# A change to a kernel

A Trainium2 kernel in raw Bass. Each change is traced through the code before it is run; then its result is given, and at the end why.

## The inputs

From the reference program:

~~~python
kernel_name = 'mk_sandwich_d1_jaxref_r4_3895c6'
_drawn_inputs = setup_inputs
def setup_inputs(seed: int=0):
    np.random.seed(seed)
    _w = jnp.asarray
    def _L0_attn_setup():
        import jax, jax.numpy as jnp
        import numpy as np
        import math
        B, S, D = (4, 512, 256)
        H = 16
        HD = D // H
        DL = 64
        LAMBDA_DECAY = 0.01
        key = jax.random.key(seed)
        ks = jax.random.split(key, 8)
        sc = lambda fan_in: 1.0 / math.sqrt(fan_in)
        return {'x': jax.random.normal(ks[0], (B, S, D), dtype=jnp.float32), 'W_q': jax.random.normal(ks[1], (D, D), dtype=jnp.float32) * sc(D), 'W_k': jax.random.normal(ks[2], (D, D), dtype=jnp.float32) * sc(D), 'W_v': jax.random.normal(ks[3], (D, D), dtype=jnp.float32) * sc(D), 'W_o': jax.random.normal(ks[4], (D, D), dtype=jnp.float32) * sc(D), 'W_down_kv': jax.random.normal(ks[5], (D, DL), dtype=jnp.float32) * sc(D), 'W_up_k': jax.random.normal(ks[6], (DL, D), dtype=jnp.float32) * sc(DL), 'W_up_v': jax.random.normal(ks[7], (DL, D), dtype=jnp.float32) * sc(DL)}
    _L0_attn_in = _L0_attn_setup()
    def _L0_ffn_setup():
        import jax, jax.numpy as jnp
        import numpy as np
        HIDDEN = 256
        N_ROUTED = 16
        N_SHARED = 2
        TOP_K = 2
        MID_R = HIDDEN // 4
        MID_S = HIDDEN // 2
        key = jax.random.key(seed)
        ks = jax.random.split(key, 8)
        s = 0.02
        return {'x': jax.random.normal(ks[0], (2, 256, HIDDEN), dtype=jnp.float32), 'router_w': jax.random.normal(ks[1], (HIDDEN, N_ROUTED), dtype=jnp.float32) * s, 'wg_r': jax.random.normal(ks[2], (N_ROUTED, HIDDEN, MID_R), dtype=jnp.float32) * s, 'wu_r': jax.random.normal(ks[3], (N_ROUTED, HIDDEN, MID_R), dtype=jnp.float32) * s, 'wd_r': jax.random.normal(ks[4], (N_ROUTED, MID_R, HIDDEN), dtype=jnp.float32) * s, 'wg_s': jax.random.normal(ks[5], (N_SHARED, HIDDEN, MID_S), dtype=jnp.float32) * s, 'wu_s': jax.random.normal(ks[6], (N_SHARED, HIDDEN, MID_S), dtype=jnp.float32) * s, 'wd_s': jax.random.normal(ks[7], (N_SHARED, MID_S, HIDDEN), dtype=jnp.float32) * s}
    _L0_ffn_in = _L0_ffn_setup()
    _d = {'L0_attn_x': _L0_attn_in['x'], 'L0_attn_W_q': _L0_attn_in['W_q'], 'L0_attn_W_k': _L0_attn_in['W_k'], 'L0_attn_W_v': _L0_attn_in['W_v'], 'L0_attn_W_o': _L0_attn_in['W_o'], 'L0_attn_W_down_kv': _L0_attn_in['W_down_kv'], 'L0_attn_W_up_k': _L0_attn_in['W_up_k'], 'L0_attn_W_up_v': _L0_attn_in['W_up_v'], 'L0_ffn_router_w': _L0_ffn_in['router_w'], 'L0_ffn_wg_r': _L0_ffn_in['wg_r'], 'L0_ffn_wu_r': _L0_ffn_in['wu_r'], 'L0_ffn_wd_r': _L0_ffn_in['wd_r'], 'L0_ffn_wg_s': _L0_ffn_in['wg_s'], 'L0_ffn_wu_s': _L0_ffn_in['wu_s'], 'L0_ffn_wd_s': _L0_ffn_in['wd_s']}
    _x0 = _d['L0_attn_x']
    _d['L0_attn_x'] = jax.random.normal(jax.random.fold_in(jax.random.key(seed), 1), (2, 2048, 256), dtype=_x0.dtype)
    del _x0
    return _d
def setup_inputs(seed=0):
    import zlib
    import numpy as np
    out = dict(_drawn_inputs(seed))
    spreads = {}
    factors = {}
    for name, (base, spread) in spreads.items():
        noise = np.random.default_rng([zlib.crc32(name.encode()), seed]).standard_normal(out[name].shape)
        drawn = base * np.exp(spread * noise) if base else spread * noise
        out[name] = jnp.asarray(drawn.astype(out[name].dtype))
    for name, factor in factors.items():
        out[name] = (out[name] * factor).astype(out[name].dtype)
    return out
~~~

## The kernel

This version passes the check below. Parts that the changes do not touch are left out, as marked.

~~~python
import numpy as np
import concourse.bass as bass
from concourse import mybir
from contextlib import ExitStack
F32 = mybir.dt.float32
U32 = mybir.dt.uint32
I32 = mybir.dt.int32
BF16 = mybir.dt.bfloat16
F32R = mybir.dt.float32r
ALU = mybir.AluOpType
ACT = mybir.ActivationFunctionType
AX = mybir.AxisListType
P = 128
B, S, D = 2, 2048, 256
T = B * S
H, HD = 16, 16
# ... lines 17 to 20 left out
KT = S // P
CH = 512
QC = S // CH
CT = CH // P
NB = T // CH
NE, MR = 16, 64
NSH, MS = 2, 128
HT = (NSH * MS + NE * MR) // P
EPT = P // MR
LN_EPS = 1e-5
TOP_EPS = 1e-9
SAFE = 60.0
STACK_ROWS = 6 * HD
STACK_DMAS = 12
TILE_ROWS = 4 * HD
HALVES_DMAS = 16
BF16_ONES = float(np.array([0x3F803F80], np.uint32).view(np.float32)[0])
PRIME = 2
FLAGS = 936
def aligned(at):
    return (at + 31) // 32 * 32
def emit(nc, io):
    ctx = ExitStack()
    with ctx:
        sb = lambda n, s, d=F32: ctx.enter_context(nc.sbuf_tensor(n, s, d))
        given = []
        def sem(n):
            given.append(nc.alloc_semaphore(n))
            return given[-1]
        ident = sb("ident", [P, P])
        small = sb("small", [P, 2096])
        xT = sb("xT", [P, KD, T])
        V_all = sb("V_all", [P, B * H, KT, HD])
        decay = sb("decay", [P, 2, S])
        w_qk = sb("w_qk", [P, 2, KD, D])
        w_unit = sb("w_unit", [P, 2, KD, P])
        stack_at = aligned(nc.sbuf_base)
        stack = sb("stack", [P, 2, 4, S], BF16)
        part = sb("part", [P, 2, 2, 3, CH], BF16)
        work_at = aligned(nc.sbuf_base)
        work = sb("work", [P, 17408])
        K_st = nc.alloc_sbuf_tensor_at("K_st", [P, 2, 2, S], F32R, offset=stack_at)
        Q_st = nc.alloc_sbuf_tensor_at("Q_st", [P, 2, 2, S // 2], F32R, offset=work_at + 4 * 3 * S)
        ps = ctx.enter_context(nc.psum_tensor("ps", [P, 8, CH], F32))
        dram = lambda n, s: nc.dram_tensor(n, s, F32, kind="Internal").ap()
        attn_dram = dram("attn_dram", [T, D])
        halves_dram = nc.dram_tensor("halves_dram", [4, 2, B * H, HD, S], F32, kind="Internal").ap()
        parts_dram = nc.dram_tensor("parts_dram", [4, 3, B * H, HD, S], BF16, kind="Internal").ap()
        common = dict(nc=nc, io=io, sem=sem, ident=ident, xT=xT, V_all=V_all, decay=decay, small=small,
                      w_qk=w_qk, w_unit=w_unit, stack=stack, part=part, work=work, ps=ps,
                      attn_dram=attn_dram, parts_dram=parts_dram, halves_dram=halves_dram, K_st=K_st, Q_st=Q_st)
        prologue(**common)
        layer(**common, attend=attention)
        flags = small[:, FLAGS:FLAGS + B * H // 2 + 1].bitcast(I32)
        beyond = nc.values_load(flags[0:1, 0:1], min_val=0, max_val=1)
        with nc.If(beyond == 1):
            nc.all_engine_barrier()
            nc.clear_and_free_semaphores(given)
            nc.all_engine_barrier()
            common["sem"] = lambda n: nc.alloc_semaphore("s_" + n)
            prologue_shifted(**common)
            layer(**common, attend=attention_shifted)
def carve(t, at, *shape):
    n = int(np.prod(shape))
    v = t[:, at:at + n]
    names = "abcd"[:len(shape)]
    if len(shape) > 1:
        v = v.rearrange(f"p ({' '.join(names)}) -> p {' '.join(names)}", **{k: s for k, s in zip(names[1:], shape[1:])})
    return v
def diagonal_masks(small):
    return carve(small, 1840, P), carve(small, 1968, P)
def chunk_at(c):
    return slice(c * CH, (c + 1) * CH) if isinstance(c, int) else bass.ds(c * CH, CH)
def store_parts(sp, parts_dram, part, rows, cols, which, done):
    for a in range(2):
        dst = parts_dram[2 * which + a].rearrange("i h d s -> i (h d) s")[:, rows, cols]
        sp.dma_start(dst.rearrange("i r s -> r i s"), part[:, which, a]).then_inc(done, 16)
def load_stack(sp, stack, parts_dram, m, par, done):
    for kind in range(4):
        src = parts_dram[kind].rearrange("i h d s -> i (h d) s")[:, bass.ds(m * HD, HD)]
        for pt, row, count in ((0, 0, 3), (1, 3, 2), (2, 5, 1)):
# ... lines 102 to 109 stand in the diff
def load_halves(sp, K_st, Q_st, halves_dram, m, par, done):
    for a in range(2):
        keys = halves_dram[2 + a].rearrange("i h d s -> i (h d) s")[:, bass.ds(m * HD, HD)]
        queries = halves_dram[a].rearrange("i h d s -> i (h d) s")[:, bass.ds(m * HD, HD)]
        for g in range(2):
            for i in range(2):
                at = g * TILE_ROWS + 2 * HD * i
                src = keys[i:i + 1].to_broadcast([2, HD, S])
                sp.dma_start(K_st[at:at + 2 * HD, par, a, :].bitcast(F32), src).then_inc(done, 16)
                src = queries[:, :, g * (S // 2):(g + 1) * (S // 2)]
                sp.dma_start(Q_st[at:at + 2 * HD, par, a, :].bitcast(F32), src).then_inc(done, 16)
def prologue(nc, io, sem, ident, xT, V_all, decay, small, w_qk, w_unit, K_st, Q_st, work, ps, halves_dram, **_):
    w_k = carve(work, 0, KD, D)
    w_v = carve(work, 512, KD, D)
    w_q = carve(work, 1024, KD, D)
    w_kv = carve(work, 1536, KD, D)
    w_kvT = carve(work, 2048, KD, D)
    w_dn = carve(work, 2560, KD, LAT)
    w_uk = carve(work, 2688, D)
    w_uv = carve(work, 2944, D)
    w_cT = carve(work, 3200, D)
    w_veff = carve(work, 3456, KD, D)
    xin = carve(work, 4096, 4, CT, D)
    xn = carve(work, 8192, 2, CT, D)
    bn = carve(small, 0, NB, CT, 6)
    mv = carve(small, 192, NB, CT, 2)
    ve = carve(small, 256, NB, CT)
    rs = carve(small, 288, NB, CT)
    mhalf = carve(small, 320, CT)
    neg_mean = carve(small, 324, NB, CT)
    shift = carve(small, 356, NB, CT)
    bound = carve(small, 928, 2)
    bound_new = carve(small, 930, 2)
    split = carve(work, 12288, 2, CH)
    part = carve(work, 13312, 2, 2, 2, CH)
    ident_in, w_in, dec_in = sem("ident_in"), sem("w_in"), sem("dec_in")
    x_in = [sem(f"x_in{i}") for i in range(4)]
    kv_sum, kvT_ps, kvT_sb = sem("kv_sum"), sem("kvT_ps"), sem("kvT_sb")
    cT_ps, cT_sb, eff_ps, eff_sb = sem("cT_ps"), sem("cT_sb"), sem("eff_ps"), sem("eff_sb")
    stats, aggr, var_eps, rstd, xn_ready = sem("stats"), sem("aggr"), sem("var_eps"), sem("rstd"), sem("xn_ready")
    proj_ps, proj_free, prep_link, prep_sb, w_set, bound_set, shift_c, stack_in = (sem("p_" + n) for n in (
        "proj_ps", "proj_free", "prep_link", "prep_sb", "w_set", "bound_set", "shift_c", "stack_in"))
    parts_out = [sem(f"p_out{i}") for i in range(2)]
    half_set, xT_ps, xT_sb, v_ps, v_sb = sem("half_set"), sem("xT_ps"), sem("xT_sb"), sem("v_ps"), sem("v_sb")
    x_dram = io["L0_attn_x"].rearrange("b s d -> (b s) d").rearrange("(n j p) d -> n p j d", j=CT, p=P)
    rows = lambda w: w.rearrange("(k p) n -> p k n", p=P)
    with nc.Block() as block:
        @block.sync
        def _(sp):
            sp.dma_start(ident[:, :], io["c_ident"]).then_inc(ident_in, 16)
            for dst, name in ((w_k, "L0_attn_W_k"), (w_v, "L0_attn_W_v"), (w_dn, "L0_attn_W_down_kv"), (w_q, "L0_attn_W_q")):
                sp.dma_start(dst, rows(io[name])).then_inc(w_in, 16)
            sp.dma_start(w_uk[0:LAT], io["L0_attn_W_up_k"]).then_inc(w_in, 16)
            sp.dma_start(w_uv[0:LAT], io["L0_attn_W_up_v"]).then_inc(w_in, 16)
            def load_block(n):
                if n >= 4:
                    sp.wait_ge(xn_ready, n - 3)
                sp.dma_start(xin[:, n % 4], x_dram[n]).then_inc(x_in[n % 4], 16)
            for n in range(4):
                load_block(n)
            for r in range(P // STRIP):
                for sign in range(2):
                    sp.dma_start(decay[STRIP * r:STRIP * (r + 1), sign, :], io["c_decay"][sign]).then_inc(dec_in, 16)
            for mask, dst in enumerate(diagonal_masks(small)):
                sp.dma_start(dst, io["c_diag"][mask]).then_inc(dec_in, 16)
            for n in range(4, NB):
                load_block(n)
            for k in range(2 * QC):
                sp.wait_ge(prep_sb, k + 1)
                c, which = divmod(k, 2)
                store_halves(sp, halves_dram, part, slice(0, P), c, which, parts_out[which])
            for which in range(2):
                sp.wait_ge(parts_out[which], 2 * 16 * QC)
            sp.wait_ge(xn_ready, NB)
            load_halves(sp, K_st, Q_st, halves_dram, 0, 0, stack_in)
            sp.wait_ge(w_in, 6 * 16)
            sp.wait_ge(dec_in, 10 * 16)
            sp.wait_ge(stack_in, 16 * HALVES_DMAS)
        @block.gpsimd
        def _(pool):
# ... lines 190 to 200 left out
        def _(dve):
            def prepare(k):
# ... lines 203 to 210 left out
                nc.vector.tensor_tensor(split[:, 0], src, decay[:, which, chunk_at(c)], ALU.mult)
                nc.vector.tensor_tensor(split[:, 1], src, decay[:, 1 - which, chunk_at(c)], ALU.mult)
# ... lines 213 to 246 left out
        def _(pe):
# ... lines 248 to 271 left out
            for n in range(NB):
# ... lines 273 to 286 left out
                if n < QC:
                    for which in range(2):
# ... lines 289 to 293 left out
                        for k in range(KD):
                            m = nc.tensor.matmul(ps[:, i % 4], w_unit[:, which, k], xT[:, k, n * CH:(n + 1) * CH], start=k == 0, stop=k == KD - 1)
                        m.then_inc(proj_ps, 1)
        @block.scalar
        def _(act):
# ... lines 299 to 310 left out
            for n in range(NB):
                if n < NB - 1:
                    normalise(n + 1)
                for k in range(KD):
                    act.wait_ge(xT_ps, 2 * n + k + 1)
                    nc.scalar.copy(xT[:, k, n * CH:(n + 1) * CH], ps[:, 4 + k, :]).then_inc(xT_sb, 1)
# ... lines 317 to 322 left out
def attention(nc, sem, ident, xT, V_all, decay, small, w_qk, w_unit, K_st, Q_st, work, ps, attn_dram, halves_dram, first_block, **_):
    probs = carve(work, 0, 3, S)
    Vg = carve(work, 10240, 2, KT, STRIP)
    O_sb = carve(work, 11264, CH)
    att = carve(work, 11776, KT, 2 * HD)
    split = carve(work, 12288, 2, CH)
    part = carve(work, 13312, 2, 2, 2, CH)
# ... lines 330 to 338 left out
    names = ("vg w proj_ps proj_free prep_link prep_sb sc_ps masked exp_done pv_done o_sb oT_ps rden_sb att_sb").split()
    s_ = {n: sem("a_" + n) for n in names}
    s_.update(att_out=sem("a_att_out"), stk0=sem("a_stk0"), stk1=sem("a_stk1"), out0=sem("a_out0"), out1=sem("a_out1"))
    vg_set, bd_all, bd_link, flag = sem("vg_set"), sem("a_bd_all"), sem("a_bd_link"), sem("a_flag")
    wait = lambda eng, name, v: eng.wait_ge(s_[name], v + PRIME)
    prime = lambda eng, *ns: [eng.sem_inc(s_[n], PRIME) for n in ns]
    NSTEP = KT
    HALF = S // 2
# ... lines 347 to 351 left out
    chunk = lambda c: slice(c * CH, (c + 1) * CH)
    def cut(lo, hi):
        while lo < hi:
            end = min(hi, (lo // CH + 1) * CH)
            yield lo, end
            lo = end
    def score_pieces(kt, half):
        a, z = half * HALF, (half + 1) * HALF
        own = kt * P
        for lo, hi in cut(a, min(z, own)):
            yield lo, hi - lo, RISE
        for lo, hi in cut(max(a, own), z):
            yield lo, hi - lo, FALL
    def half_of(s, half):
        return 2 * ((2 * s + half) % (ACC // 2))
    def halves_done(n, s, half):
        h = 2 * s + half
        return n * NHALF + (h - 1 if h < 2 else h - 2)
# ... lines 370 to 373 left out
    def own_block(s):
        at = s * P % HALF
        bank = half_of(s, s * P // HALF) + at // CH
        return ps[:, bank, at % CH:at % CH + P]
# ... lines 378 to 384 left out
    with nc.Block() as block:
        @block.sync
        def _(sp):
            def store_att(it):
                wait(sp, "att_sb", 2 * it + 2)
                dst = attn_dram.rearrange("(b t p) (u d) -> b u p t d", b=B, p=P, d=2 * HD)
                sp.dma_start(dst[bass.ds(it // (H // 2), 1), bass.ds(it % (H // 2), 1)].rearrange("b u p t d -> p (b u t) d"), att).then_inc(s_["att_out"], 16)
            def pair(it, prep, first, last):
                for par in range(2):
                    n = it * 2 + par
                    end = last and par
                    if par == 1 and prep:
                        for which in range(2):
                            wait(sp, "prep_sb", 2 * it + which + 1)
                            store_halves(sp, halves_dram, part, bass.ds((it // PPU + 1) * P, P), it % PPU, which, s_[f"out{which}"])
                    if not end:
                        wait(sp, "sc_ps", n * NHALF)
# ... lines 402 to 404 left out
                        load_halves(sp, K_st, Q_st, halves_dram, n + 1, 1 - par, s_[f"stk{1 - par}"])
                    if par == 0 and not first:
                        store_att(it - 1)
                    if end:
# ... lines 409 to 412 left out
                        wait(sp, "sc_ps", n * NHALF)
                        first_block["weights"](sp, 0)
            pairs(sp, pair)
            wait(sp, "sc_ps", B * H * NHALF)
# ... lines 417 to 420 left out
        def _(pool):
            first_block["gpsimd_start"](pool)
            prime(pool, "vg", "w", "att_out", "stk0", "stk1", "out0", "out1")
            def values(m, par):
                nc.gpsimd.tensor_copy(Vg[:, par, :, 0:HD], V_all[:, bass.ds(m, 1)].rearrange("p o k d -> p (o k) d")).then_inc(s_["vg"], 1)
            def weights(half):
                nc.gpsimd.tensor_copy(w_unit[:, :, :, :], w_qk[:, :, :, bass.ds(half * P, P)]).then_inc(s_["w"], 1)
# ... lines 428 to 432 left out
            def pair(it, prep, first, last):
                for par in range(2):
# ... lines 435 to 441 left out
                    else:
                        wait(pool, "prep_sb", PREPS)
                        nc.gpsimd.tensor_tensor(after_bd, bound[:, 0:1], bound[:, 1:2], ALU.mult)
                        nc.gpsimd.partition_all_reduce(bound_all, bound, P, bass.bass_isa.ReduceOp.max).then_inc(bd_all, 1)
                        first_block["first_factors"](pool, 0)
                        first_block["second_factors"](pool, 0)
            pairs(pool, pair)
        @block.vector
        def _(dve):
            first_block["vector_start"](dve)
            prime(dve, *"proj_free prep_link prep_sb masked o_sb rden_sb att_sb".split())
            def mask(n, s):
                wait(dve, "sc_ps", n * NHALF + 2 * s + s * P // HALF + 1)
                nc.vector.tensor_tensor(own_block(s), own_block(s), dmask, ALU.mult).then_inc(s_["masked"], 1)
            def prepare(piece, c, which, k, bank):
                at = chunk_at(c)
                pt = part[:, which]
                if piece == 0:
                    wait(dve, "prep_sb", k)
                    wait(dve, "proj_ps", k + 1)
                    wait(dve, f"out{which}", k // 2 * 32)
                    nc.vector.tensor_tensor(split[:, 0], ps[:, bank], decay[:, which, at], ALU.mult)
                    nc.vector.tensor_tensor(split[:, 1], ps[:, bank], decay[:, 1 - which, at], ALU.mult)
                elif piece == 1:
                    nc.vector.tensor_reduce(bound_new[:, which:which + 1], ps[:, bank], AX.X, ALU.max, apply_absolute_value=True).then_inc(s_["proj_free"], 1)
                    wait(dve, "proj_free", k + 1)
                    nc.vector.tensor_tensor(bound[:, which:which + 1], bound[:, which:which + 1], bound_new[:, which:which + 1], ALU.max)
                    nc.vector.tensor_copy(pt[:, :, 0].bitcast(F32R), split).then_inc(s_["prep_link"], 1)
                elif piece == 2:
                    wait(dve, "prep_link", k + 1)
                    nc.vector.tensor_tensor(pt[:, :, 1].bitcast(F32R), split, pt[:, :, 0], ALU.subtract).then_inc(s_["prep_sb"], 1)
            def copy_sums(m, par):
                wait(dve, "pv_done", (m + 1) * NSTEP)
                nc.vector.tensor_copy(O_sb, ps[:, ACC + par]).then_inc(s_["o_sb"], 1)
            def normalise(m, par):
                wait(dve, "oT_ps", m + 1)
                oT = ps[:, ACC + par].rearrange("p (j c d) -> p j c d", j=CT, c=QC)
                nc.vector.reciprocal(rden, oT[:, :, :, HD]).then_inc(s_["rden_sb"], 1)
                wait(dve, "rden_sb", m + 1)
                if par == 0:
                    wait(dve, "att_out", m // 2 * 16)
                dst = att[:, :, par * HD:(par + 1) * HD].rearrange("p (c j) d -> p j c d", c=QC)
                nc.vector.tensor_tensor(dst, oT[:, :, :, 0:HD], rden.unsqueeze(3).to_broadcast([P, CT, QC, HD]),
                                        ALU.mult).then_inc(s_["att_sb"], 1)
            def set_flag():
                dve.wait_ge(bd_all, 1)
                nc.vector.tensor_tensor(bound_new[:, 0:1], bound_all[:, 0:1], bound_all[:, 1:2], ALU.mult).then_inc(bd_link, 1)
                dve.wait_ge(bd_link, 1)
                nc.vector.tensor_scalar(flags[:, 0:1], bound_new[:, 0:1], SAFE, None, ALU.is_gt).then_inc(flag, 1)
            def pair(it, prep, first, last):
                for par in range(2):
                    n = it * 2 + par
                    idle = ACC + 1 - par
                    for s in range(NSTEP):
                        mask(n, s)
                        if s == 2 and not (first and par == 0):
                            copy_sums(n - 1, 1 - par)
                        if s == 5 and not (first and par == 0):
                            normalise(n - 1, 1 - par)
                        if prep and par == 0 and s >= 8 and s < 11:
                            prepare(s - 8, it % PPU, 0, 2 * it, idle)
                        if prep and par == 0 and s >= 12 and s < 15:
                            prepare(s - 12, it % PPU, 1, 2 * it + 1, idle)
                        if last and par:
                            if s == 7:
                                set_flag()
                                first_block["constants"](dve)
                            if s == 11:
                                first_block["first_statistics"](dve, 0)
                            if s == 12:
                                first_block["first_norm"](dve, 0)
                            if s == 13:
                                first_block["second_statistics"](dve, 0)
            pairs(dve, pair)
            copy_sums(B * H - 1, 1)
            normalise(B * H - 1, 1)
            first_block["top_two"](dve, 0)
        @block.tensor
        def _(pe):
            first_block["tensor_start"](pe)
            prime(pe, *"proj_ps sc_ps pv_done oT_ps".split())
            def project(at, which, bank):
                for k in range(KD):
# ... lines 525 to 539 stand in the diff
                    m = nc.tensor.matmul(ps[STRIP * c:STRIP * (c + 1), ACC + par], Vg[:, par, s], probs[:, probs_of(par, s), chunk(c)],
                                         start=s == 0, stop=s == NSTEP - 1, skip_group_check=True)
                m.then_inc(s_["pv_done"], 1)
            def transposes(m, par):
                wait(pe, "o_sb", m + 1)
                for j in range(CT):
                    i = nc.tensor.transpose(ps[:, ACC + par, j * P:(j + 1) * P], O_sb[:, j * P:(j + 1) * P], ident[:, :])
                i.then_inc(s_["oT_ps"], 1)
            def pair(it, prep, first, last):
                for par in range(2):
                    n = it * 2 + par
                    idle = ACC + 1 - par
                    end = last and par
                    wait(pe, "vg", n + 1)
# ... lines 554 to 565 stand in the diff
                            at = ((it // PPU + 1) // KD) * S + (it % PPU) * CH
                            if s == 7:
                                wait(pe, "w", it + 1)
                                if not first:
                                    wait(pe, "att_sb", n)
                                project(at, 0, idle)
                            if s == 11:
                                wait(pe, "proj_free", 2 * it + 1)
                                project(at, 1, idle)
                        if end:
                            if s == 7:
                                wait(pe, "att_sb", n)
                                first_block["constants"](pe)
                            if 7 <= s < 11:
                                first_block["router"](pe, 0, first_block["T1"] + s - 7)
                            if s == 15:
                                for k in range(KD):
                                    first_block["router"](pe, 0, first_block["T2"] + k)
            pairs(pe, pair)
            for s in (NSTEP - 2, NSTEP - 1):
                products(1, B * H - 1, s)
            first_block["router"](pe, 0, first_block["LG"])
            transposes(B * H - 1, 1)
            first_block["router"](pe, 0, first_block["CT_"])
        @block.scalar
        def _(act):
            first_block["scalar_start"](act)
            prime(act, "exp_done")
            def pair(it, prep, first, last):
                for par in range(2):
                    n = it * 2 + par
                    for s in range(NSTEP):
                        for half in range(2):
                            if half == s * P // HALF:
                                wait(act, "masked", n * NSTEP + s + 1)
                            else:
                                wait(act, "sc_ps", n * NHALF + 2 * s + half + 1)
                            if half == 0:
                                wait(act, "pv_done", tiles_done(par, n, s))
                            src = ps[:, half_of(s, half):half_of(s, half) + 2].rearrange("p a b -> p (a b)")
                            nc.scalar.activation(probs[:, probs_of(par, s), half * HALF:(half + 1) * HALF], src, ACT.Exp,
                                                 scale=SCALE).then_inc(s_["exp_done"], 1)
                        if last and par:
                            if s == 7:
                                for which in range(2):
                                    wait(act, f"out{which}", (NPAIR // PPU - 1) * (32 * QC))
                            if 7 <= s < 11:
                                first_block["copy_out"](act, 0, first_block["T1"] + s - 7)
                            if s == 14:
                                first_block["second_norm"](act, 0)
            pairs(act, pair)
            for k in range(KD):
                first_block["copy_out"](act, 0, first_block["T2"] + k)
            first_block["copy_out"](act, 0, first_block["LG"])
            first_block["exps"](act, 0)
            first_block["keep_x1"](act, 0)
            first_block["copy_out"](act, 0, first_block["CT_"])
def prologue_shifted(nc, io, sem, ident, xT, V_all, decay, small, w_qk, w_unit, stack, part, work, ps, parts_dram, **_):
    w_k = carve(work, 0, KD, D)
    w_v = carve(work, 512, KD, D)
    w_q = carve(work, 1024, KD, D)
    w_kv = carve(work, 1536, KD, D)
    w_kvT = carve(work, 2048, KD, D)
    w_dn = carve(work, 2560, KD, LAT)
    w_uk = carve(work, 2688, D)
    w_uv = carve(work, 2944, D)
    w_cT = carve(work, 3200, D)
    w_veff = carve(work, 3456, KD, D)
    xin = carve(work, 4096, 4, CT, D)
    xn = carve(work, 8192, 2, CT, D)
    bn = carve(small, 0, NB, CT, 6)
    mv = carve(small, 192, NB, CT, 2)
    ve = carve(small, 256, NB, CT)
    rs = carve(small, 288, NB, CT)
    mhalf = carve(small, 320, CT)
    neg_mean = carve(small, 324, NB, CT)
    shift = carve(small, 356, NB, CT)
    bound = carve(small, 928, 2)
    bound_new = carve(small, 930, 2)
    split = carve(work, 12288, 2, CH)
# ... lines 646 to 656 left out
    with nc.Block() as block:
        @block.sync
        def _(sp):
# ... lines 660 to 677 left out
            for k in range(2 * QC):
                sp.wait_ge(prep_sb, k + 1)
                c, which = divmod(k, 2)
                store_parts(sp, parts_dram, part, slice(0, P), chunk_at(c), which, parts_out[which])
# ... lines 682 to 708 left out
        def _(dve):
            def prepare(k):
# ... lines 711 to 718 left out
                nc.vector.tensor_tensor(split[:, 0], src, decay[:, which, chunk_at(c)], ALU.mult)
                nc.vector.tensor_tensor(split[:, 1], src, decay[:, 1 - which, chunk_at(c)], ALU.mult)
# ... lines 721 to 758 left out
        def _(pe):
# ... lines 760 to 783 left out
            for n in range(NB):
# ... lines 785 to 798 left out
                if n < QC:
                    for which in range(2):
# ... lines 801 to 805 left out
                        for k in range(KD):
                            m = nc.tensor.matmul(ps[:, i % 4], w_unit[:, which, k], xT[:, k, n * CH:(n + 1) * CH], start=k == 0, stop=k == KD - 1)
                        m.then_inc(proj_ps, 1)
        @block.scalar
        def _(act):
# ... lines 811 to 822 left out
            for n in range(NB):
                if n < NB - 1:
                    normalise(n + 1)
                for k in range(KD):
                    act.wait_ge(xT_ps, 2 * n + k + 1)
                    nc.scalar.copy(xT[:, k, n * CH:(n + 1) * CH], ps[:, 4 + k, :]).then_inc(xT_sb, 1)
# ... lines 829 to 834 left out
def attention_shifted(nc, sem, ident, xT, V_all, decay, small, w_qk, w_unit, stack, part, work, ps, attn_dram, parts_dram, first_block, **_):
    probs = carve(work, 0, 3, S)
    diag_s = carve(work, 6144, 2, S)
    Vg = carve(work, 10240, 2, KT, STRIP)
    O_sb = carve(work, 11264, CH)
    att = carve(work, 11776, KT, 2 * HD)
    split = carve(work, 12288, 2, CH)
# ... lines 842 to 856 left out
    names = ("vg w proj_ps proj_free prep_link prep_sb sc_ps exp_done pv_done o_sb oT_ps rden_sb att_sb d_ps d_sb "
             "mx_ps mx_mul mx_red mx_all mx_neg mxT_ps mx_link mx_part mx_rows z_ps z_add bd bd_link bd_all flag dg dexp").split()
    s_ = {n: sem("a_" + n) for n in names}
    s_.update(att_out=sem("a_att_out"), stk0=sem("a_stk0"), stk1=sem("a_stk1"), out0=sem("a_out0"), out1=sem("a_out1"))
    vg_set, mneg_set = sem("vg_set"), sem("mneg_set")
    wait = lambda eng, name, v: eng.wait_ge(s_[name], v + PRIME)
    prime = lambda eng, *ns: [eng.sem_inc(s_[n], PRIME) for n in ns]
    NSTEP = KT
    HALF = S // 2
# ... lines 866 to 870 left out
    chunk = lambda c: slice(c * CH, (c + 1) * CH)
    def guarded(eng, slot, body, counts):
        eng.wait_ge(mneg_set, 1)
        wait(eng, "flag", slot + 1)
        flag = eng.value_load(flags[0:1, slot:slot + 1] if isinstance(slot, int) else flags[0:1, bass.ds(slot, 1)], min_val=0, max_val=1)
# ... lines 876 to 880 left out
    def cut(lo, hi):
        while lo < hi:
            end = min(hi, (lo // CH + 1) * CH)
            yield lo, end
            lo = end
    def score_pieces(kt, half):
        a, z = half * HALF, (half + 1) * HALF
        for lo, hi in cut(a, min(z, kt * P)):
            yield lo, hi - lo, QU, KU
        for lo, hi in cut(max(a, kt * P + P), z):
            yield lo, hi - lo, QL, KL
    def half_of(s, half):
        return 2 * ((2 * s + half) % (ACC // 2))
    def halves_read(n, s, half):
        h = 2 * s + half
# ... lines 896 to 907 left out
    with nc.Block() as block:
        @block.sync
        def _(sp):
            def store_att(it):
                wait(sp, "att_sb", 2 * it + 2)
                dst = attn_dram.rearrange("(b t p) (u d) -> b u p t d", b=B, p=P, d=2 * HD)
                sp.dma_start(dst[bass.ds(it // (H // 2), 1), bass.ds(it % (H // 2), 1)].rearrange("b u p t d -> p (b u t) d"), att).then_inc(s_["att_out"], 16)
# ... lines 915 to 921 left out
            def pair(it, prep, first, last):
                for par in range(2):
                    n = it * 2 + par
                    end = last and par
                    if not end:
                        wait(sp, "sc_ps", n * NHALF)
# ... lines 928 to 933 left out
                    if end:
# ... lines 935 to 938 left out
                        wait(sp, "sc_ps", n * NHALF)
                        first_block["weights"](sp, 0)
                    if par == 0 and prep:
                        for which in range(2):
                            wait(sp, "prep_sb", 2 * it + which + 1)
                            store_parts(sp, parts_dram, part, bass.ds((it // PPU + 1) * P, P), chunk_at(it % PPU), which, s_[f"out{which}"])
# ... lines 945 to 947 left out
            wait(sp, "sc_ps", B * H * NHALF)
# ... lines 949 to 952 left out
        def _(pool):
            first_block["gpsimd_start"](pool)
            prime(pool, "dg", "bd_all", "vg", "w", "att_out", "stk0", "stk1", "out0", "out1", "mx_rows")
            def values(m, par):
                nc.gpsimd.tensor_copy(Vg[:, par, :, 0:HD], V_all[:, bass.ds(m, 1)].rearrange("p o k d -> p (o k) d")).then_inc(s_["vg"], 1)
            def weights(half):
                nc.gpsimd.tensor_copy(w_unit[:, :, :, :], w_qk[:, :, :, bass.ds(half * P, P)]).then_inc(s_["w"], 1)
            def bounds(slot):
                wait(pool, "bd", slot + 1)
                nc.gpsimd.tensor_tensor(after_bd, bound[:, 0:1], bound[:, 1:2], ALU.mult)
                nc.gpsimd.partition_all_reduce(bound_all, bound, P, bass.bass_isa.ReduceOp.max).then_inc(s_["bd_all"], 1)
# ... lines 964 to 970 left out
            def place_diagonal(n, par, kt):
# ... lines 972 to 974 left out
                at = slice(kt * P, (kt + 1) * P)
# ... lines 976 to 995 left out
        def _(dve):
            first_block["vector_start"](dve)
            prime(dve, *"proj_free prep_link prep_sb o_sb rden_sb att_sb d_sb mx_mul mx_red mx_all mx_neg mx_link mx_part z_add bd bd_link flag".split())
            def prepare(c, which, k, bank):
                at = slice(c * CH, (c + 1) * CH) if isinstance(c, int) else bass.ds(c * CH, CH)
# ... lines 1001 to 1016 left out
            def set_flag(slot):
# ... lines 1018 to 1020 left out
                at = flags[:, slot:slot + 1] if isinstance(slot, int) else flags[:, bass.ds(slot, 1)]
# ... lines 1022 to 1034 left out
            def diagonals(m, par, bank):
                if not isinstance(m, int) or m > 1:
# ... lines 1037 to 1042 left out
            def maxima(m, par, bank):
# ... lines 1044 to 1056 left out
                if not isinstance(m, int) or m:
# ... lines 1058 to 1100 left out
        def _(pe):
            first_block["tensor_start"](pe)
            prime(pe, *"proj_ps sc_ps pv_done oT_ps d_ps mx_ps mxT_ps z_ps".split())
            def project(at, which, bank):
                for k in range(KD):
                    m = nc.tensor.matmul(ps[:, bank], w_unit[:, which, k], xT[:, k, at:at + CH] if isinstance(at, int) else xT[:, k, bass.ds(at, CH)],
                                         start=k == 0, stop=k == KD - 1)
                m.then_inc(s_["proj_ps"], 1)
            def scores(par, n, s, half):
                wait(pe, "exp_done", halves_read(n, s, half))
                for q0, w, q, k in score_pieces(s, half):
                    m = nc.tensor.matmul(ps[:, half_of(s, half) + q0 // CH % 2, q0 % CH:q0 % CH + w],
                                         stack[0:ROWS + 3, par, k, s * P:(s + 1) * P],
                                         stack[0:ROWS + 3, par, q, q0:q0 + w], start=True, stop=True)
                m.then_inc(s_["sc_ps"], 1)
            def products(par, n, s):
                wait(pe, "dg", n * KT + s + 1)
                wait(pe, "exp_done", n * NHALF + 2 * s + 2)
# ... lines 1119 to 1133 left out
            def maxima(m, par, bank):
                for t in range(KT):
                    for kc in range(QC):
                        if t or kc:
                            wait(pe, "mx_red", m * (KT * QC) + t * QC + kc)
                        lo, hi = kc * CH, (kc + 1) * CH
# ... lines 1140 to 1161 left out
            def pair(it, prep, first, last):
                for par in range(2):
# ... lines 1164 to 1167 left out
                    for s in range(NSTEP):
                        scores(par, n, s, 0)
# ... lines 1170 to 1173 left out
                        scores(par, n, s, 1)
                        if s == 2 and not (first and par == 0):
                            transposes(n - 1, 1 - par)
                        if par == 0 and prep:
                            at = ((it // PPU + 1) // KD) * S + (it % PPU) * CH
# ... lines 1179 to 1211 left out
        def _(act):
            first_block["scalar_start"](act)
            prime(act, "exp_done", "dexp")
            def pair(it, prep, first, last):
                for par in range(2):
# ... lines 1217 to 1220 left out
                    for s in range(NSTEP):
                        for half in range(2):
                            wait(act, "sc_ps", n * NHALF + 2 * s + half + 1)
                            if half == 0:
                                wait(act, "pv_done", buffer_used(par, n, s))
                            src = ps[:, half_of(s, half):half_of(s, half) + 2].rearrange("p a b -> p (a b)")
                            a, z = half * HALF, (half + 1) * HALF
# ... lines 1228 to 1231 left out
                            e.then_inc(s_["exp_done"], 1)
# ... lines 1233 to 1239 left out
def layer(nc, io, sem, ident, xT, V_all, decay, small, w_qk, w_unit, stack, part, work, ps, attn_dram, attend, **rest):
# ... lines 1241 to 1250 left out
    hid = carve(work, 0, HT, CH)
    gate = carve(work, 5120, 2, CH)
# ... lines 1253 to 1257 left out
    aT, x2s = carve(work, 15360, KD, CH), carve(work, 16384, KD, CH)
# ... lines 1259 to 1273 left out
    s_ = {n: sem("f_" + n) for n in names}
    out_done = [sem(f"out_done{i}") for i in range(2)]
    wait = lambda eng, name, v: eng.wait_ge(s_[name], v + PRIME)
# ... lines 1277 to 1285 left out
    tiles_at = lambda n: slice(n * CT, (n + 1) * CT) if isinstance(n, int) else bass.ds(n * CT, CT)
    block_of = lambda ap, n: ap[:, bass.ds(n, 1)].rearrange("p o j d -> p (o j) d")
# ... lines 1288 to 1290 left out
    def load_up(sp, i, k):
        r, s = (("L0_ffn_wg_r", "L0_ffn_wg_s"), ("L0_ffn_wu_r", "L0_ffn_wu_s"))[i]
        rows = slice(k * P, (k + 1) * P)
# ... lines 1294 to 1311 left out
    def copy_out(act, r, use):
# ... lines 1313 to 1320 left out
        elif use < LG:
            nc.scalar.copy(x2s[:, use - T2], ps[:, R])
            e = nc.scalar.copy(xT[:, use - T2, chunk_at(r)], ps[:, R])
        elif use == LG:
            e = nc.scalar.copy(lg, ps[:, R, 0:CT * NE].rearrange("p (j e) -> p j e", j=CT))
        else:
            e = nc.scalar.copy(combT[:, chunk_at(r)], ps[0:3 * NE, R])
# ... lines 1328 to 1339 left out
        bank = ps[:, R]
# ... lines 1341 to 1393 left out
    def top_two(dve, r):
# ... lines 1395 to 1417 left out
        for i in range(2):
            at = slice(i * NE, (i + 1) * NE)
# ... lines 1420 to 1431 left out
    def sync_weights(sp, half):
        if half == 0:
# ... lines 1434 to 1440 left out
        for par in range(2):
# ... lines 1442 to 1501 left out
    with nc.Block() as block:
# ... lines 1503 to 1549 left out
        def _(pe):
            pe.wait_ge(c_in, 4 * 16)
            pe.wait_ge(ffn_in, 16 * (4 * KD))
            def body(n, par, r):
                x = lambda k: xT[:, k, chunk_at(n)]
                slot = lambda use: router(pe, r, use) if r is not None else None
                wait(pe, "r_cp", n * USES + CT_)
                for h in range(HT):
# ... lines 1558 to 1569 left out
                    if h >= NSH:
                        nc.tensor.matmul(ps[:, C], sel[:, h - NSH], combT[:, chunk_at(n)], start=True, stop=True).then_inc(c_ps, 1)
# ... lines 1572 to 1634 left out
def constants():
    t = np.arange(S, dtype=np.float64) - S // 2
    decay = np.exp(np.array([-DECAY, DECAY])[:, None, None] * np.broadcast_to(t, (STRIP, S)))
# ... lines 1638 to 1645 left out
def kernel(**inputs):
# ... lines 1647 to 1652 left out
    for name, a in [(n, _np.ascontiguousarray(inputs[n])) for n in _INS] + list(constants().items()):
        arrays[f"in_{name}"] = a
        io[name] = nc.dram_tensor(f"in_{name}", a.shape, _mybir.dt.from_np(a.dtype), kind="ExternalInput").ap()
    io["out"] = nc.dram_tensor("out_0", (B, S, D), _mybir.dt.float32, kind="ExternalOutput").ap()
# ... lines 1657 to 1659 left out
~~~

## The check

Each version is built for the chip and then run in the instruction-level simulator with its race detector on. The run must end, and the outputs must be finite and agree with the reference within bounds. A version can fail by a data race, a semaphore race, a deadlock, NaN or inf, wrong values, a read of memory that it has not written, or a refusal by the build. The simulator fills memory that was never written with NaN and refuses most reads of bytes that still belong to an earlier tile.

## Change 1, to the kernel above

~~~diff
--- before.py
+++ after.py
@@ -102,8 +102,7 @@
             parts = src[pt:pt + 1].to_broadcast([count, HD, S]) if kind < 2 else src[0:count]
             sp.dma_start(stack[row * HD:(row + count) * HD, par, kind, :], parts).then_inc(done, 16)
 def store_halves(sp, halves_dram, part, rows, c, which, done):
-    at = (c % 2) * (S // 2) + (c // 2) * CH if which == 0 else c * CH
-    cols = slice(at, at + CH) if isinstance(at, int) else bass.ds(at, CH)
+    cols = chunk_at(c)
     for a in range(2):
         dst = halves_dram[2 * which + a].rearrange("i h d s -> i (h d) s")[:, rows, cols]
         sp.dma_start(dst.rearrange("i r s -> r i s"), part[:, which, a]).then_inc(done, 16)
@@ -525,15 +524,20 @@
                     m = nc.tensor.matmul(ps[:, bank], w_unit[:, which, k], xT[:, k, at:at + CH] if isinstance(at, int) else xT[:, k, bass.ds(at, CH)],
                                          start=k == 0, stop=k == KD - 1)
                 m.then_inc(s_["proj_ps"], 1)
-            def scores(par, n, s, half):
-                wait(pe, "exp_done", halves_done(n, s, half))
-                for q0, w, a in score_pieces(s, half):
-                    c = q0 // CH
-                    tile = slice(c % 2 * TILE_ROWS, (c % 2 + 1) * TILE_ROWS)
-                    at = c // 2 * CH + q0 % CH
-                    m = nc.tensor.matmul(ps[:, half_of(s, half) + c % 2, q0 % CH:q0 % CH + w],
-                                         K_st[tile, par, a, s * P:(s + 1) * P], Q_st[tile, par, a, at:at + w], start=True, stop=True)
-                m.then_inc(s_["sc_ps"], 1)
+            def scores(par, n, s):
+                wait(pe, "exp_done", halves_done(n, s, 1))
+                halves = [list(score_pieces(s, half)) for half in range(2)]
+                late = len(halves[0]) > len(halves[1])
+                order = [(0, 0), (1, 0), (0, 1), (0, 2), (1, 1)] if late else [(half, i) for i in range(3) for half in range(2)]
+                for half, i in order:
+                    if i < len(halves[half]):
+                        q0, w, a = halves[half][i]
+                        tile = slice(half * TILE_ROWS, (half + 1) * TILE_ROWS)
+                        m = nc.tensor.matmul(ps[:, half_of(s, half) + q0 // CH % 2, q0 % CH:q0 % CH + w],
+                                             K_st[tile, par, a, s * P:(s + 1) * P], Q_st[tile, par, a, q0 % HALF:q0 % HALF + w],
+                                             start=True, stop=True)
+                        if i == len(halves[half]) - 1:
+                            m.then_inc(s_["sc_ps"], 1)
             def products(par, n, s):
                 wait(pe, "exp_done", n * NHALF + 2 * s + 2)
                 for c in range(QC):
@@ -554,12 +558,11 @@
                     if not (first and par == 0):
                         wait(pe, "stk" + str(par), (it + par) * (16 * HALVES_DMAS))
                     for s in range(NSTEP):
-                        scores(par, n, s, 0)
+                        scores(par, n, s)
                         if s >= 2:
                             products(par, n, s - 2)
                         elif not (first and par == 0):
                             products(1 - par, n - 1, NSTEP - 2 + s)
-                        scores(par, n, s, 1)
                         if s == 4 and not (first and par == 0):
                             transposes(n - 1, 1 - par)
                         if par == 0 and prep:
~~~

### Trace

1. Diff in order.
Hunk 1: `store_halves` writes columns `chunk_at(c)` of `halves_dram` for queries too. Previously queries had even chunks first and odd chunks second.
Hunk 2: `scores(par, n, s)` emits both halves interleaved, with one wait on `exp_done`. The row tile is picked by `half`, the query column is `q0 % HALF`, and `sc_ps` is incremented on each half's last piece.
Hunk 3: one call to `scores` stands before `products`. The later call for half 1 is gone.

2. Query layout. Does the store match the load and the read?
The store puts chunk c at DRAM columns 512c to 512c+511. `load_halves` is unchanged: `queries[:, :, g * (S // 2):(g + 1) * (S // 2)]` goes to rows `g * TILE_ROWS` onward. So rows 0..63 of `Q_st` hold queries 0..1023, and rows 64..127 hold 1024..2047.
The read for half 1, q0 = 1536, uses rows 64..127 at columns 1536 % 1024 = 512, which is chunk 3. For half 0, q0 = 640 uses rows 0..63 at column 640. Widths stay inside one chunk because of `cut`, so the end is at most 1024, the size of the `Q_st` free axis.
Keys are loaded whole into both row groups, so `K_st[tile, par, a, s*P:(s+1)*P]` is the same data in either tile. Both callers of `store_halves` pass through the same function. The prologue passes an int c and the pair loop passes `it % PPU`; `chunk_at` handles the two forms. The shifted path uses `parts_dram` and is untouched. Layout agrees.

3. Piece lists. Does every piece get issued, and does each half end with its own increment?
s=0: half 0 has FALL 0..512 and 512..1024; half 1 has two FALL pieces. The order is (0,0),(1,0),(0,1) inc,(1,1) inc.
s=1: half 0 is RISE 0..128, FALL 128..512, FALL 512..1024, three pieces. Half 1 has two, so `late` holds: (0,0),(1,0),(0,1),(0,2) inc,(1,1) inc.
s=4: half 0 is RISE 0..512 and FALL 512..1024, so two and two.
s=8: both have two. s=9: half 1 has three (1024..1152, 1152..1536, 1536..2048), and the order is (0,0),(1,0),(0,1) inc,(1,1),(1,2) inc. s=15 is likewise three in half 1.
Without `late`, s=1 would have incremented for half 1 first; the `late` order prevents that. In every case half 0's increment is issued before half 1's.

4. Can the two increments land out of order, now that they sit on different row tiles?
Before, the last piece of a half was always an odd chunk, hence always tile 1. Now half 0 ends on tile 0 and half 1 on tile 1, and the two can overlap in the array. The Trainium skill (TensorE: Matmul & The Clock Gate) states that MATMULs start and end in program order even when row tiles run concurrently, and that one increment on the last is sound. So `sc_ps` = 2s+1 means half 0 is complete and 2s+2 means both are. The waits `n * NHALF + 2 * s + half + 1` on ACT and the mask wait on DVE keep their meaning.

5. PSUM banks. Can the two row tiles write one bank at once?
The Trainium skill (PSUM — Partial Sum Buffer) says different row tiles may not access one bank at the same time. `ps` has eight banks, with `ACC + par` for sums. The line setting ACC is left out, but two accumulators at the top of eight fit ACC = 6, giving three score slots of two banks.
s=0: half 0 on tile 0 writes banks 0,1; half 1 on tile 1 writes banks 2,3. s=1: h=2 uses 4,5 and h=3 uses 0,1. s=2: h=4 uses 2,3 and h=5 uses 4,5. Within a step the two slots always differ, and within a slot only one row tile writes.
Bank 0 passes from tile 0 (h=0) to tile 1 (h=3) only after the exponential of h=0, by the wait in step 6. Several pieces in one bank with `start=True` cover disjoint columns and none accumulates further, so clearing bits loses nothing.

6. Reuse of slots. Is one wait enough for both halves?
`halves_done(n, s, 1)` for s=1 is h=3, giving 32n+1, so h=0 is read; half 0 (h=2) needs only 32n+0. At s=7, h=15 gives 32n+13, covering halves 0..12; h=14 needs 0..11 and h=15 needs 0..12. At s=15, h=31 gives 32n+29.
At s=0, h=1 gives 32n+0: all exponentials of the previous head are done, stronger than the 32n−1 that h=0 needs. Since the value for half 1 is never below that for half 0, the single wait covers both.
The mask's DVE write precedes the exponential through `masked`, so the own block is covered also. While ACT reads half 0, TensorE may still write half 1, but in other banks.

7. Deadlock: does moving the stronger wait ahead of `products` close a cycle?
At step s, PE now waits for the exponential of (s−1, half 0) before issuing `products(s-2)`. ACT before that exponential waits `pv_done` at `tiles_done(par, n, s-1)`; `probs` has three slots, so in a middle step it needs the product of s−4, issued at PE step s−2. That is already issued.
The boundary is tighter. PE `scores(1)` waits for exp(0,0), while the previous head's product 15 is issued only after it. `probs_of` and `tiles_done` are left out; both take `par`, which suggests a running index over the pair. With index (16·par+s) % 3, par 1 s=0 is slot 1, last used by index 13. Par 0 s=0 is slot 0, last used by index 30, product 14, issued at PE step 0. Par 0 s=1 takes slot 1 from index 31, product 15, issued at PE step 1; `scores(2)` waits for exp(1,0) after it. No cycle in that reading. A scheme restarting at every head would make exp(0,0) need product 15 and would hang; the printed `par` argument speaks against it.

8. Other engines in the same loops.
DVE: `copy_sums(n-1)` at s==2 needs product 15, issued at PE step 1, and precedes mask 3. PE `scores(3)` waits for exp(2,0), whose mask 2 comes before `copy_sums`. `normalise` at s==5 needs the transposes at PE step 4, fine. `prepare` at s==8 needs `project` at PE step 7, issued.
In the last head, ACT's `copy_out` after step 7 needs the router at PE step 7, issued before PE step 9 waits for exp(8,0). PE step 15 waits exp(14,0), which precedes `second_norm` on ACT.

9. Loads of the next head: `wait(sp, "sc_ps", n * NHALF)` still means every score of head n−1 is finished, because the final increment is half 1's last piece and order is kept. The opposite parity of `K_st` and `Q_st` is then free. The removed second `scores` call takes no other wait with it.

10. Operands: row starts 0 and 64 with 64 rows, moving widths up to 512, output over 128 partitions in one bank. These are the same kinds of operand as before, with only the columns different. Sums keep the same values.

11. Weighing. No fault found. The riskiest new access is the concurrent tile 0 and tile 1 writing of halves; `half_of(s, half) + q0 // CH % 2` keeps them in separate banks and the `late` order keeps the `sc_ps` counts true. The remaining doubt is the unseen `tiles_done` against the earlier wait. The forecast is a pass.

Verdict before the run: it passes the check (chance of passing: 88 in 100).

### Result

The version passed the check. It also gave the right result on a Trainium2 chip.

## Why change 1 passed

A near version failed with a data race:

~~~text
PsumBankConflict: PSUM bank conflict (core 0): Activation READ(ps) and the earlier PE WRITE(ps) both use PSUM bank 5, partitions 0-31, and nothing orders them: the earlier instruction is PE instruction #163 and engine Activation is only synchronized with PE instructions through #162.
Prior Instruction I-1967 :  PE Matmult out=[dt.float32@ps_set+2560:[[4096, 128], [1, 512]]] in=[dt.float32r@Q_st_50_set+512:[[4096, 64], [1, 512]], dt.float32r@K_st_49_set+128:[[8192, 64], [1, 128]]] start_tensor_calc=True stop_tensor_calc=True tile_size=(64, 128) tile_position=(0, 0)  update:S[a_sc_ps]++1
[cut]
~~~

From that version to this one:

~~~diff
--- before.py
+++ after.py
@@ -528,14 +528,15 @@
                 wait(pe, "exp_done", halves_done(n, s, 1))
                 halves = [list(score_pieces(s, half)) for half in range(2)]
-                for i in range(max(map(len, halves))):
-                    for half in range(2):
-                        if i < len(halves[half]):
-                            q0, w, a = halves[half][i]
-                            tile = slice(half * TILE_ROWS, (half + 1) * TILE_ROWS)
-                            m = nc.tensor.matmul(ps[:, half_of(s, half) + q0 // CH % 2, q0 % CH:q0 % CH + w],
-                                                 K_st[tile, par, a, s * P:(s + 1) * P], Q_st[tile, par, a, q0 % HALF:q0 % HALF + w],
-                                                 start=True, stop=True)
-                            if i == len(halves[half]) - 1:
-                                m.then_inc(s_["sc_ps"], 1)
+                late = len(halves[0]) > len(halves[1])
+                order = [(0, 0), (1, 0), (0, 1), (0, 2), (1, 1)] if late else [(half, i) for i in range(3) for half in range(2)]
+                for half, i in order:
+                    if i < len(halves[half]):
+                        q0, w, a = halves[half][i]
+                        tile = slice(half * TILE_ROWS, (half + 1) * TILE_ROWS)
+                        m = nc.tensor.matmul(ps[:, half_of(s, half) + q0 // CH % 2, q0 % CH:q0 % CH + w],
+                                             K_st[tile, par, a, s * P:(s + 1) * P], Q_st[tile, par, a, q0 % HALF:q0 % HALF + w],
+                                             start=True, stop=True)
+                        if i == len(halves[half]) - 1:
+                            m.then_inc(s_["sc_ps"], 1)
             def products(par, n, s):
                 wait(pe, "exp_done", n * NHALF + 2 * s + 2)
~~~

The riskiest point is that `sc_ps` is a bare count. ACT's wait for `n * NHALF + 2 * s + half + 1`, and DVE's in `mask`, read "2s+1" as half 0 finished. That holds only if half 0's increment is issued first in each step. The deciding rule comes from the code; that MATMULs also end in program order is the skill page's.

When the own block falls inside a chunk of half 0 (s = 1, 2, 3, 5, 6, 7), half 0 has three pieces and half 1 two. The near version's plain alternation gives (0,0), (1,0), (0,1), (1,1) with increment, (0,2) with increment. Half 1 then supplies count 2s+1 while half 0's last matmul is pending.

The message shows this at s = 1: `K_st` offset 128, `Q_st` offset 512, tile row 0 and `ps` offset 2560 = 5 × 512 identify half 0's last piece in bank 5. For s below 8 ACT waits for half 0 on `masked`, which DVE raises after its own wait for count 2s+1, so ACT is ordered only through #162, likely the (1,1) matmul; #163 still writes.

`late` with `[(0, 0), (1, 0), (0, 1), (0, 2), (1, 1)]` puts the increments back in order. The starting kernel was protected by issuing half 0 in a separate, earlier `scores` call.

The trace in hindsight. The forecast was right. Step 3 decided it: it listed the pieces at s = 1 and named the reversed increments that `late` prevents; step 4 added the completion order. Step 10 is false in "with only the columns different": the row tile was `c % 2` and is now `half`, so chunk 1 moves from rows 64..127 to 0..63 and chunk 2 the other way. Step 2's layout check covers that. Step 5 guessed ACC = 6; bank 5 in the message is `half_of(1, 0)` = 4 plus 1 for chunk 1, which fits three slots. Step 7 rested on the left-out `probs_of` and `tiles_done`; the pass settles that the run ends, without printing their formula.

To carry over. When matmuls of two groups are interleaved and share one counting semaphore, list the issue order for every piece count, uneven ones included, and check that each count still means the group its reader assumes.
